# A change to a kernel

A Trainium2 kernel in Tile for eight cores. Each change is traced through the code before it is run; then its result is given, and at the end why.

## The inputs

From the reference program:

~~~python
kernel_name = 'mk_decoder_postln_d1_seqx_r2_c735e5'
~~~

The reference program's inputs, by name, type and shape, before any split over the cores:

~~~text
x: bfloat16 [16, 224, 512]
ctx_1024: bfloat16 [16, 750, 512]
L0_attn_Wq: bfloat16 [32, 32]
L0_attn_Wk: bfloat16 [32, 32]
L0_attn_Wv: bfloat16 [32, 32]
L0_attn_Wu: bfloat16 [512, 512]
L0_attn_bu: bfloat16 [512]
L0_xattn_Wq: bfloat16 [512, 512]
L0_xattn_bq: bfloat16 [512]
L0_xattn_Wk: bfloat16 [512, 512]
L0_xattn_bk: bfloat16 [512]
L0_xattn_Wv: bfloat16 [512, 512]
L0_xattn_bv: bfloat16 [512]
L0_ffn_wf: bfloat16 [512, 512]
L0_ffn_uf: bfloat16 [512, 512]
L0_ffn_bf: bfloat16 [512]
L0_ffn_wi: bfloat16 [512, 512]
L0_ffn_ui: bfloat16 [512, 512]
L0_ffn_bi: bfloat16 [512]
L0_ffn_wc: bfloat16 [512, 512]
L0_ffn_uc: bfloat16 [512, 512]
L0_ffn_bc: bfloat16 [512]
L0_ffn_wo: bfloat16 [512, 512]
L0_ffn_uo: bfloat16 [512, 512]
L0_ffn_bo: bfloat16 [512]
L0_ffn_in_c: bfloat16 [512]
~~~

## The kernel

This version passes the check below.

~~~python
from contextlib import ExitStack
import concourse.bass as bass
import concourse.tile as tile
from concourse import mybir
from concourse.kernels.custom_comms.mesh import tile_mesh_alltoall_device
from concourse.libnrt import PhysicalAddress, get_dma_mask_from_physical, logical_to_physical_core_id
F32 = mybir.dt.float32
BF = mybir.dt.bfloat16
AF = mybir.ActivationFunctionType
ALU = mybir.AluOpType
AX = mybir.AxisListType
GROUPS = [list(range(8))]
NEG = -1.0e30
D = 512
B = 224
HB = 112
T2 = 750
NB = 28
NENG = 8
def to_rank0(arm):
    dst = logical_to_physical_core_id(arm.logical - arm.logical % 8, arm.node_id_4)
    mask = get_dma_mask_from_physical(arm.pa.phys, dst)
    eng = [e for e in range(16) if mask >> e & 1][:NENG]
    assert len(eng) == NENG
    pa = PhysicalAddress.from_phys(dst)
    return pa.pnc, pa.rid, sum(1 << e for e in eng)
def input_shard_spec():
    return {}
def kernel(tc, ins, outs):
    nc = tc.nc
    out = outs[0]
    pid = nc.partition_id()
    pe, dve, act, pool = nc.tensor, nc.vector, nc.scalar, nc.gpsimd
    with (
        tc.sbuf_pool(name="consts", bufs=1) as cp,
        tc.sbuf_pool(name="work", bufs=2) as wp,
        tc.psum_pool(name="ps_s", bufs=2) as ps_s,
        tc.psum_pool(name="ps_m", bufs=2) as ps_m,
        tc.psum_pool(name="ps_z", bufs=1) as ps_z,
    ):
        early = ExitStack()
        ep = early.enter_context(tc.sbuf_pool(name="early", bufs=1))
        x = ins["x"]
        ctx = ins["ctx_1024"]
        dma = nc.sync
        def sb(shape, name, dt=BF, **kw):
            return cp.tile(shape, dt, name=name, **kw)
        xT = [sb([128, 4, 240], f"xT{p}") for p in range(2)]
        xn = [sb([128, 2, D], f"xn{p}") for p in range(2)]
        cT = [ep.tile([128, 4, 752], BF, name=f"cT{p}") for p in range(2)]
        cn = [ep.tile([128, 6, D], BF, name=f"cn{p}") for p in range(2)]
        def load_x(p):
            row = pid + 8 * p
            dma.dma_start_transpose(
                out=xT[p][:, :, 0:B], in_=x[bass.ds(row, 1), :, :].rearrange("o b d -> (o b) d")
            )
            dma.dma_start(
                out=xn[p][0:HB], in_=x[bass.ds(row, 1), :, :].rearrange("o (h p) d -> (o p) h d", p=HB)
            )
            for h in range(2):
                dma.dma_start(out=xn[p][HB:HB + 1, h, :], in_=ins["L0_attn_bu"][:].unsqueeze(0))
        def load_ctx_t(p):
            src = ctx[bass.ds(pid + 8 * p, 1), :, :].rearrange("o b d -> (o b) d")
            dma.dma_start_transpose(out=cT[p][:, :, 0:736], in_=src[0:736, :])
            dma.dma_start_transpose(out=cT[p][:, :, 736:752], in_=src[734:750, :])
        def load_ctx_n(p):
            src = ctx[bass.ds(pid + 8 * p, 1), :, :].rearrange("o b d -> (o b) d")
            dma.dma_start(out=cn[p][:, 0:5, :], in_=src[0:640, :].rearrange("(k p) d -> p k d", p=128))
            dma.dma_start(out=cn[p][0:110, 5, :], in_=src[640:750, :])
        slot = {"L0_attn_Wu": "sA", "L0_ffn_wo": "sA", "L0_xattn_Wq": "sB", "L0_ffn_uo": "sB"}
        def load_wT(name):
            t = sb([128, 4, D], "T_" + name, tag=slot.get(name, "T_" + name))
            dma.dma_start_transpose(out=t[:], in_=ins[name][:, :])
            return t
        def load_w(name):
            t = sb([128, 4, D], "N_" + name, tag=slot.get(name, "N_" + name))
            dma.dma_start(out=t[:], in_=ins[name][:, :].rearrange("(k p) d -> p k d", p=128))
            return t
        def load_col(name):
            t = sb([128, 4], "C_" + name)
            with nc.allow_non_contiguous_dma(reason="small bias"):
                dma.dma_start(out=t[:], in_=ins[name][:].rearrange("(k p) -> p k", p=128))
            return t
        w3 = sb([32, 3, 32], "w3")
        load_x(0)
        for i, n in enumerate(("L0_attn_Wq", "L0_attn_Wk", "L0_attn_Wv")):
            nc.scalar.dma_start(out=w3[:, i, :], in_=ins[n][:, :])
        wuT = load_wT("L0_attn_Wu")
        wq = load_w("L0_xattn_Wq")
        wk = load_w("L0_xattn_Wk")
        bq = load_col("L0_xattn_bq")
        load_x(1)
        gb = [load_col("L0_ffn_b" + g) for g in "ifc"]
        inc = load_col("L0_ffn_in_c")
        load_ctx_t(0)
        x1s = [[sb([128, D], f"x1_{p}{i}") for i in range(2)] for p in range(2)]
        for p in range(2):
            for i in range(2):
                dma.dma_start(out=x1s[p][i][HB:HB + 1, :], in_=ins["L0_xattn_bv"][:].unsqueeze(0))
        load_ctx_n(0)
        wvT = load_wT("L0_xattn_Wv")
        gW = [load_wT("L0_ffn_w" + g) for g in "ifc"]
        gU = [load_wT("L0_ffn_u" + g) for g in "ifc"]
        load_ctx_n(1)
        bo = sb([1, D], "bo")
        dma.dma_start(out=bo[:], in_=ins["L0_ffn_bo"][:].unsqueeze(0))
        onesr = sb([1, 128], "onesr")
        dve.memset(onesr[:], 1.0)
        warm = sb([1, 8], "warm")
        act.activation(warm[:], onesr[:, 0:8], AF.Exp)
        ident = sb([128, 128], "ident")
        pool.memset(ident[:], 0.0)
        pool.affine_select(out=ident[:], in_=ident[:], pattern=[[-1, 128]], base=0, channel_multiplier=1,
                           compare_op=ALU.not_equal, fill=1.0)
        id4 = sb([32, 4, 32], "id4")
        dve.memset(id4[:], 0.0)
        dve.tensor_copy(id4[:], ident[0:32, 0:32].unsqueeze(1).to_broadcast([32, 4, 32]))
        maskS = sb([HB, 4, HB], "maskS")
        dve.memset(maskS[:], 0.0)
        pool.affine_select(out=maskS[:], in_=maskS[:], pattern=[[0, 4], [-1, HB]], base=0, channel_multiplier=1,
                           compare_op=ALU.is_ge, fill=NEG)
        oh = sb([128, 4, 128], "oh")
        dve.memset(oh[:], 0.0)
        for r in range(4):
            pool.affine_select(out=oh[32 * r:32 * r + 32], in_=oh[32 * r:32 * r + 32], pattern=[[-1, 4], [0, 128]],
                               base=0, channel_multiplier=1, compare_op=ALU.not_equal, fill=1.0)
        identb = sb([128, 128], "identb")
        pool.memset(identb[:], 0.0)
        pool.affine_select(out=identb[:], in_=identb[:], pattern=[[-1, 128]], base=0, channel_multiplier=1,
                           compare_op=ALU.not_equal, fill=1.0)
        pool.affine_select(out=identb[:, 0:HB], in_=identb[:, 0:HB], pattern=[[0, HB]], base=-HB, channel_multiplier=1,
                           compare_op=ALU.not_equal, fill=1.0)
        mhalf = sb([128, 2], "mhalf", F32)
        dve.memset(mhalf[:], -0.5)
        xo, qT, yT, PT0, PT1, q2T, UT, nm = [], [], [], [], [], [], [], []
        for p in range(2):
            xo.append(ep.tile([HB, 2, 16, 33], BF, name=f"xo{p}"))
            dve.memset(xo[p][:, :, :, 32:33], 1.0)
            dve.memset(xT[p][:, :, B:240], 0.0)
            qT.append(sb([128, 4, 240], f"qT{p}"))
            dve.memset(qT[p][:, :, B:240], 0.0)
            PT0.append(ep.tile([HB, 2, 16, 128], BF, name=f"PT0{p}"))
            dve.memset(PT0[p][:, :, :, HB:128], 0.0)
            PT1.append(sb([HB, 16, 128], f"PT1{p}"))
            dve.memset(PT1[p][:, :, HB:128], 0.0)
            nm.append(sb([HB, 2, 4, 32], f"nm{p}"))
            dve.memset(nm[p][:], 0.0)
            for lst, nme in ((yT, "yT"), (q2T, "q2T"), (UT, "UT")):
                ts = []
                for i in range(2):
                    t = sb([128, 4, 128], f"{nme}{p}{i}")
                    dve.memset(t[:, :, HB:128], 0.0)
                    ts.append(t)
                lst.append(ts)
        zi = [0]
        def misc(name, dt=F32, n=512, z=False):
            if z:
                zi[0] ^= 1
                return ps_z.tile([128, n], dt, name=name, tag=f"Z{zi[0]}")
            return ps_m.tile([128, n], dt, name=name, tag="misc")
        def stile(name):
            return ps_s.tile([128, 2, 512], F32, name=name, tag="S")
        wqr = sb([32, 4, 32], "wqr")
        dve.tensor_copy(wqr[:], w3[:, 0, :].unsqueeze(1).to_broadcast([32, 4, 32]))
        aq = sb([128, 128], "aq")
        wv4 = sb([128, 128], "wv4")
        dve.memset(aq[:], 0.0)
        dve.memset(wv4[:], 0.0)
        pt = misc("pa")
        pe.matmul(pt[:, 0:32], lhsT=wqr[:].rearrange("p r c -> p (r c)"), rhs=w3[:, 1, :], start=True, stop=True)
        for r in range(4):
            q = slice(32 * r, 32 * r + 32)
            (dve.tensor_scalar if r % 2 else lambda o, i, s, _, __: act.activation(o, i, AF.Copy, scale=s))(
                aq[q, q], pt[q, 0:32], float(D) ** -0.5, None, ALU.mult)
        pt = misc("pv")
        pe.matmul(pt[:, 0:32], lhsT=id4[:].rearrange("p r c -> p (r c)"), rhs=w3[:, 2, :], start=True, stop=True)
        for r in range(4):
            q = slice(32 * r, 32 * r + 32)
            dve.tensor_copy(wv4[q, q], pt[q, 0:32])
        wvu = sb([128, 4, D], "wvu")
        def fold_self():
            for g in range(4):
                pt = misc("pvu", z=True)
                pe.matmul(pt[:], lhsT=wv4[:], rhs=wuT[:, g, :], start=True, stop=True)
                act.copy(wvu[:, g, :], pt[:])
                yield
        wa = sb([128, 4, D], "wa")
        bqk = sb([128, 4], "bqk", F32)
        def fold_xattn():
            for dc in range(4):
                pt = misc("pwa", z=True)
                for k in range(4):
                    pe.matmul(pt[:], lhsT=wq[:, k, dc * 128:dc * 128 + 128], rhs=wk[:, k, :], start=(k == 0), stop=(k == 3))
                act.copy(wa[:, dc, :], pt[:])
                yield
            pt = misc("pbq", z=True)
            for dc in range(4):
                for k in range(4):
                    pe.matmul(pt[:, dc:dc + 1], lhsT=wk[:, k, dc * 128:dc * 128 + 128], rhs=bq[:, k:k + 1],
                              start=(k == 0), stop=(k == 3))
            dve.tensor_copy(bqk[:], pt[:, 0:4])
        gbs = sb([128, 3, 4], "gbs", F32)
        GS = (2.0, 2.0, 4.0)
        def prep_gates():
            for q in range(3):
                pool.tensor_scalar(gbs[:, q, :], gb[q][:], GS[q], None, ALU.mult)
            dve.tensor_scalar(gU[2][:], gU[2][:], 2.0, None, ALU.mult)
        last_pow = {}
        def layernorm(dst, src, tag):
            st = wp.tile([HB, 6], F32, name="st_" + tag)
            mv = wp.tile([HB, 2], F32, name="mv_" + tag)
            rs = wp.tile([HB, 1], F32, name="rs_" + tag)
            dve.bn_stats(st[:], src)
            dve.bn_aggr(mv[:], st[:])
            dve.tensor_scalar(rs[:], mv[:, 1:2], 1e-5, None, ALU.add)
            last_pow[tag] = pool.tensor_tensor(rs[:], rs[:], mhalf[0:HB, 0:1], ALU.pow)
            if tag == "a":
                dve.tensor_scalar(dst, src, mv[:, 0:1], rs[:], ALU.subtract, ALU.mult)
            else:
                nb = wp.tile([HB, 1], F32, name="nb_" + tag)
                dve.scalar_tensor_tensor(nb[:], mv[:, 0:1], -1.0, rs[:], ALU.mult, ALU.mult)
                act.activation(dst, src, AF.Identity, bias=nb[:], scale=rs[:])
        snd = [sb([128, 8, 4, NB], f"snd{p}", tag=f"snd{p}") for p in range(2)]
        rcv = [sb([128, 8, 4, NB], f"rcv{p}") for p in range(2)]
        def self_attention(p, z):
            pool.tensor_copy(xo[p][:, :, :, 0:32], xn[p][0:HB].rearrange("p i (h c) -> p i h c", c=32))
            for gg in range(2):
                pt = misc("pq", z=z)
                for g2 in range(2):
                    pe.matmul(pt[:, g2 * B:(g2 + 1) * B], lhsT=aq[:], rhs=xT[p][:, gg * 2 + g2, 0:B], start=True, stop=True)
                act.copy(qT[p][:, gg * 2:gg * 2 + 2, 0:B], pt[:, 0:2 * B].rearrange("p (g b) -> p g b", g=2))
                yield
            nmp = wp.tile([HB, 2, 4, 4], F32, name="nmp")
            nmT = wp.tile([128, 2, HB], BF, name="nmT")
            def row_max(ib, jb, u):
                S = stile("S")
                diag = ib == jb
                if diag:
                    for r2 in range(2):
                        pe.matmul(S[:, r2, 0:448], lhsT=ident[0:HB, :], rhs=maskS[:].rearrange("p g j -> p (g j)"),
                                  start=True, stop=False, skip_group_check=True)
                for g in range(4):
                    for r2 in range(2):
                        q = slice(32 * (2 * u + r2), 32 * (2 * u + r2) + 32)
                        pe.matmul(S[:, r2, g * HB:(g + 1) * HB],
                                  lhsT=qT[p][q, g, ib * HB:ib * HB + 128],
                                  rhs=xT[p][q, g, jb * HB:(jb + 1) * HB],
                                  start=(not diag and g == 0), stop=True, skip_group_check=True)
                sv = S[0:HB, :, 0:448].rearrange("p r (g j) -> p r g j", g=4)
                dst = nm[p][:, 0, 2 * u:2 * u + 2, 0:4] if ib == 0 else nmp[:, jb, 2 * u:2 * u + 2, :]
                dve.tensor_reduce(dst, sv, axis=AX.X, op=ALU.max, negate=True)
            def max_T(ib):
                if ib:
                    dve.tensor_tensor(nm[p][:, 1, :, 0:4], nmp[:, 0], nmp[:, 1], ALU.min)
                ptb = misc("pnm", BF, 1024, z=z)
                pe.transpose(ptb[:, 0:HB], nm[p][:, ib].rearrange("p r g -> p (r g)"), ident[0:HB, 0:HB])
                dve.tensor_copy(nmT[:, ib, :], ptb[:, 0:HB])
            def exps(ib, jb, u):
                S = stile("S2")
                for g in range(4):
                    for r2 in range(2):
                        q = slice(32 * (2 * u + r2), 32 * (2 * u + r2) + 32)
                        pe.matmul(S[:, r2, g * HB:(g + 1) * HB],
                                  lhsT=xT[p][q, g, jb * HB:jb * HB + 128],
                                  rhs=qT[p][q, g, ib * HB:(ib + 1) * HB],
                                  start=(g == 0), stop=False, skip_group_check=True)
                    for r2 in range(2):
                        q = slice(32 * (2 * u + r2), 32 * (2 * u + r2) + 32)
                        pe.matmul(S[:, r2, g * HB:(g + 1) * HB], lhsT=oh[q, g, :], rhs=nmT[q, ib, :],
                                  start=False, stop=True, skip_group_check=True)
                sv = S[0:HB, :, 0:448].rearrange("p r (g j) -> p r g j", g=4)
                if jb == 0:
                    dst = PT0[p][:, ib, 8 * u:8 * u + 8, 0:HB]
                else:
                    dst = PT1[p][:, 8 * u:8 * u + 8, 0:HB]
                act.activation(dst.rearrange("p (r g) i -> p r g i", r=2), sv, AF.Exp)
                if ib == jb:
                    pool.affine_select(out=dst, in_=dst, pattern=[[0, 8], [1, HB]], base=0, channel_multiplier=-1,
                                       compare_op=ALU.is_ge, fill=0.0)
            def values(ib):
                Y = stile("Y")
                for r in range(4):
                    for g in range(4):
                        h, q = 4 * g + r, 4 * r + g
                        o = Y[:, h // 8, (h % 8) * 33:(h % 8) * 33 + 33]
                        first = r == 0 and g in (0, 2)
                        pe.matmul(o, lhsT=PT0[p][:, ib, q, :], rhs=xo[p][:, 0, h, :],
                                  start=first, stop=(ib == 0), skip_group_check=True)
                        if ib:
                            pe.matmul(o, lhsT=PT1[p][:, q, :], rhs=xo[p][:, 1, h, :],
                                      start=False, stop=True, skip_group_check=True)
                yv = Y[0:HB, :, 0:264].rearrange("p t (h c) -> p t h c", c=33)
                rec = wp.tile([HB, 2, 8], F32, name="rec")
                dve.reciprocal(rec[:], yv[:, :, :, 32])
                yn = wp.tile([HB, 2, 8, 32], BF, name="yn")
                dve.tensor_tensor(yn[:], yv[:, :, :, 0:32], rec[:].unsqueeze(3).to_broadcast([HB, 2, 8, 32]), ALU.mult)
                ptb = misc("pyt", BF, 1024, z=z)
                ynf = yn[:].rearrange("p t h c -> p (t h c)")
                for g in range(4):
                    pe.transpose(ptb[:, g * HB:(g + 1) * HB], ynf[:, g * 128:(g + 1) * 128], ident[0:HB, 0:HB])
                act.copy(yT[p][ib][:, :, 0:HB], ptb[:, 0:4 * HB].rearrange("p (g b) -> p g b", g=4))
            row_max(0, 0, 0)
            yield
            row_max(0, 0, 1)
            yield
            row_max(1, 1, 0)
            max_T(0)
            yield
            row_max(1, 1, 1)
            yield
            exps(0, 0, 0)
            yield
            row_max(1, 0, 0)
            yield
            exps(0, 0, 1)
            yield
            row_max(1, 0, 1)
            yield
            max_T(1)
            values(0)
            yield
            for jb in (1, 0):
                for u in range(2):
                    exps(1, jb, u)
                    yield
            values(1)
            yield
        def out_proj(p, ib, z):
            pt = misc("po", z=z)
            pe.matmul(pt[:], lhsT=identb[0:HB + 1, :], rhs=xn[p][0:HB + 1, ib, :], start=True, stop=False)
            for g in range(4):
                pe.matmul(pt[:], lhsT=yT[p][ib][:, g, :], rhs=wvu[:, g, :], start=False, stop=(g == 3))
            layernorm(x1s[p][ib][0:HB, :], pt[0:HB, :], "a")
        def cross_attention(p, ib):
            x1 = x1s[p][ib]
            x1T = wp.tile([128, 4, HB], BF, name="x1T")
            ptb = misc("pxt", BF, 1024)
            for k in range(4):
                pe.transpose(ptb[:, k * HB:(k + 1) * HB], x1[0:HB, k * 128:(k + 1) * 128], ident[0:HB, 0:HB])
            act.copy(x1T[:], ptb[:, 0:4 * HB].rearrange("p (k b) -> p k b", k=4))
            yield
            pt = misc("pq2")
            for dc in range(4):
                for k in range(4):
                    pe.matmul(pt[:, dc * HB:(dc + 1) * HB], lhsT=wa[:, k, dc * 128:(dc + 1) * 128], rhs=x1T[:, k, :],
                              start=(k == 0), stop=(k == 3))
            qt = q2T[p][ib]
            dve.tensor_tensor(qt[:, :, 0:HB], pt[:, 0:4 * HB].rearrange("p (k b) -> p k b", k=4),
                              bqk[:].unsqueeze(2).to_broadcast([128, 4, HB]), ALU.add)
            yield
            S = stile("Sx")
            for k in range(4):
                pe.matmul(S[:, 0, :], lhsT=qt[:, k, :], rhs=cT[p][:, k, 0:512], start=(k == 0), stop=(k == 3), skip_group_check=True)
                pe.matmul(S[:, 1, 0:224], lhsT=qt[:, k, :], rhs=cT[p][:, k, 512:736], start=(k == 0), stop=(k == 3), skip_group_check=True)
                pe.matmul(S[:, 1, 224:238], lhsT=qt[:, k, :], rhs=cT[p][:, k, 738:752], start=False, stop=(k == 3), skip_group_check=True)
            sv = S[0:HB].rearrange("p t j -> p (t j)")[:, 0:T2]
            nmx = wp.tile([HB, 1], F32, name="nmx")
            dve.tensor_reduce(nmx[:], sv, axis=AX.X, op=ALU.max, negate=True)
            P = wp.tile([HB, 768], BF, name="P")
            sm = wp.tile([HB, 1], F32, name="sm")
            act.activation(P[:, 0:T2], sv, AF.Exp, bias=nmx[:], accum_out=sm[:])
            rr = wp.tile([HB, 1], F32, name="rr")
            dve.reciprocal(rr[:], sm[:])
            dve.tensor_scalar(P[:, 0:T2], P[:, 0:T2], rr[:], None, ALU.mult)
            yield
            ptb = misc("pR", BF, 1024)
            for c in range(6):
                w = 128 if c < 5 else 110
                pe.transpose(ptb[0:w, c * HB:(c + 1) * HB], P[:, c * 128:c * 128 + w], ident[0:HB, 0:HB])
            PT2 = wp.tile([128, 6, HB], BF, name="PT2")
            dve.tensor_copy(PT2[:, 0:3, :], ptb[:, 0:3 * HB].rearrange("p (k b) -> p k b", k=3))
            act.copy(PT2[:, 3:5, :], ptb[:, 3 * HB:5 * HB].rearrange("p (k b) -> p k b", k=2))
            dve.tensor_copy(PT2[0:110, 5, :], ptb[0:110, 5 * HB:6 * HB])
            yield
            pt = misc("pu")
            for dc in range(4):
                for c in range(6):
                    w = 128 if c < 5 else 110
                    pe.matmul(pt[:, dc * HB:(dc + 1) * HB], lhsT=cn[p][0:w, c, dc * 128:(dc + 1) * 128], rhs=PT2[0:w, c, :],
                              start=(c == 0), stop=(c == 5))
            act.copy(UT[p][ib][:, :, 0:HB], pt[:, 0:4 * HB].rearrange("p (g b) -> p g b", g=4))
            yield
            pt = misc("pxo")
            pe.matmul(pt[:], lhsT=identb[0:HB + 1, :], rhs=x1[0:HB + 1, :], start=True, stop=False)
            for k in range(4):
                pe.matmul(pt[:], lhsT=UT[p][ib][:, k, :], rhs=wvT[:, k, :], start=False, stop=(k == 3))
            x2 = wp.tile([HB, D], BF, name="x2")
            layernorm(x2[:], pt[0:HB, :], "b")
            yield
            ptb = misc("px2", BF, 1024)
            for k in range(4):
                pe.transpose(ptb[:, k * HB:(k + 1) * HB], x2[:, k * 128:(k + 1) * 128], ident[0:HB, 0:HB])
            act.copy(snd[p][:, 4 * ib:4 * ib + 4].rearrange("p s k b -> p k s b"),
                     ptb[:, 0:4 * HB].rearrange("p (k s b) -> p k s b", k=4, s=4))
            yield
        def exchange(p):
            tc.hold_ready_signals(GROUPS, last_pow["b"].ins)
            tile_mesh_alltoall_device(
                tc,
                rcv[p][:].rearrange("p r k b -> p r (k b)"),
                snd[p][:].rearrange("p r k b -> p r (k b)"),
                replica_groups=GROUPS,
            )
        XP = [sb([128, 2, 6, 8, NB], f"XP{p}") for p in range(2)]
        def gate_inputs(p, th):
            n = 4 * NB
            ts = slice(4 * th, 4 * th + 4)
            for hf in range(2):
                for q in range(3):
                    pt = misc("pg")
                    for o2 in range(2):
                        oc = 2 * hf + o2
                        for k in range(4):
                            pe.matmul(pt[:, o2 * n:(o2 + 1) * n], lhsT=gW[q][:, k, oc * 128:(oc + 1) * 128],
                                      rhs=rcv[p][:, ts, k, :], start=(k == 0), stop=(k == 3))
                    if q == 1:
                        for o2 in range(2):
                            act.activation(XP[p][:, hf, q * 2 + o2, ts, :].rearrange("p t b -> p (t b)"), pt[:, o2 * n:(o2 + 1) * n],
                                           AF.Identity, bias=gbs[:, q, 2 * hf + o2:2 * hf + o2 + 1], scale=GS[q])
                    else:
                        dve.scalar_tensor_tensor(
                            XP[p][:, hf, q * 2:q * 2 + 2, ts, :].rearrange("p o t b -> p o (t b)"),
                            pt[:, 0:2 * n].rearrange("p (o n) -> p o n", o=2), GS[q],
                            gbs[:, q, 2 * hf:2 * hf + 2].unsqueeze(2).to_broadcast([128, 2, n]), ALU.mult, ALU.add)
                    yield
        state = {}
        def scan_init():
            for hf in range(2):
                G = wp.tile([128, 4, 2, NB], F32, name=f"G{hf}")
                sbf = wp.tile([128, 2, NB], BF, name=f"sb{hf}")
                src = inc[:, 2 * hf:2 * hf + 2].unsqueeze(2).to_broadcast([128, 2, NB])
                dve.tensor_scalar(G[:, 3], src, 2.0, None, ALU.mult)
                dve.tensor_scalar(sbf[:], src, 2.0, None, ALU.mult)
                state[hf] = (G, sbf)
        def scan(p):
            for t in range(8):
                Z = [ps_z.tile([128, 512], F32, name=f"Zs{hf}", tag=f"Z{hf}")[:, 0:6 * NB].rearrange("p (q b) -> p q b", b=NB)
                     for hf in range(2)]
                for hf in range(2):
                    pe.matmul(Z[hf], lhsT=ident[:], rhs=XP[p][:, hf, :, t, :], start=True, stop=False, skip_group_check=True)
                def mm(hf, ks):
                    for q in range(3):
                        for o2 in range(2):
                            oc = 2 * hf + o2
                            for k in ks:
                                pe.matmul(Z[hf][:, q * 2 + o2, :], lhsT=gU[q][:, k, oc * 128:(oc + 1) * 128],
                                          rhs=state[k // 2][1][:, k % 2, :], start=False, stop=(k == 3), skip_group_check=True)
                mm(0, (0, 1))
                mm(1, (0, 1))
                mm(0, (2, 3))
                mm(1, (2, 3))
                for hf in range(2):
                    G = state[hf][0]
                    act.activation(G[:, 0:3], Z[hf].rearrange("p (q o) b -> p q o b", q=3), AF.Tanh, scale=0.25)
                    ab = wp.tile([128, 2, 2, NB], F32, name=f"ab{hf}")
                    dve.scalar_tensor_tensor(ab[:].rearrange("p q o b -> p (q o b)"), G[:, 0:2].rearrange("p q o b -> p (q o b)"), 1.0,
                                             G[:, 2:4].rearrange("p q o b -> p (q o b)"), ALU.add, ALU.mult)
                    Gn = wp.tile([128, 4, 2, NB], F32, name=f"G{hf}")
                    sbf = wp.tile([128, 2, NB], BF, name=f"sb{hf}")
                    dve.scalar_tensor_tensor(sbf[:], ab[:, 1], 0.5, ab[:, 0], ALU.mult, ALU.add)
                    dve.scalar_tensor_tensor(Gn[:, 3], ab[:, 1], 0.5, ab[:, 0], ALU.mult, ALU.add)
                    state[hf] = (Gn, sbf)
                yield
        rp = {}
        def repack(p):
            rp[p] = sb([128, 4, 8, NB], f"rp{p}", tag=f"snd{1 - p}")
            pool.tensor_copy(rp[p][:], rcv[p][:].rearrange("p t k b -> p k t b"))
        def seq(*gens):
            for g in gens:
                yield from g
        def call(f, *a):
            f(*a)
            yield
        def run(*pairs, until=None):
            live = [[g, n] for g, n in pairs]
            while live:
                if until:
                    for _ in range(until[1]):
                        next(until[0], None)
                for e in list(live):
                    for _ in range(e[1]):
                        if next(e[0], live) is live:
                            live.remove(e)
                            break
        head = self_attention(0, False)
        for _ in range(4):
            next(head)
        run((head, 1), (seq(fold_self(), fold_xattn()), 1))
        filler = self_attention(1, True)
        run(
            (seq(call(out_proj, 0, 0, False), cross_attention(0, 0)), 1),
            (seq(call(out_proj, 0, 1, False), cross_attention(0, 1)), 1),
            until=(filler, 2),
        )
        exchange(0)
        load_ctx_t(1)
        woT = load_wT("L0_ffn_wo")
        uoT = load_wT("L0_ffn_uo")
        prep_gates()
        scan_init()
        for _ in gate_inputs(0, 0):
            pass
        def second():
            yield from filler
            a = seq(call(out_proj, 1, 0, False), cross_attention(1, 0))
            b = seq(call(out_proj, 1, 1, False), cross_attention(1, 1))
            for _ in a:
                yield
                if next(b, a) is a:
                    break
                yield
            yield from b
            exchange(1)
            yield
            yield from gate_inputs(1, 0)
            yield from gate_inputs(1, 1)
        run((scan(0), 1), (gate_inputs(0, 1), 2), (second(), 3))
        H = []
        def rows(rt, k):
            return rp[rt // 2][:, k, (rt % 2) * 4:(rt % 2) * 4 + 4, :].rearrange("p t b -> p (t b)")
        def out_pre():
            repack(0)
            repack(1)
            H.extend(stile("H") for _ in range(2))
            yield
            for rt in range(4):
                hv = H[rt // 2][0:HB, rt % 2, :]
                pe.matmul(hv, lhsT=onesr[:, 0:HB], rhs=bo[:], start=True, stop=False, skip_group_check=True)
                for k in range(4):
                    pe.matmul(hv, lhsT=rows(rt, k), rhs=woT[:, k, :], start=False, stop=False, skip_group_check=True)
                    if k % 2:
                        yield
        run((scan(1), 1), (out_pre(), 1))
        early.close()
        with tc.sbuf_pool(name="outp", bufs=1) as op:
            every = op.tile([HB, 4, 8, D], BF, name="every")
            c4 = sb([128, 4, 4, NB], "c4")
            for hf in range(2):
                dve.tensor_scalar(c4[:, 2 * hf:2 * hf + 2], state[hf][0][:, 3].unsqueeze(2).to_broadcast([128, 2, 4, NB]), 0.5,
                                  None, ALU.mult)
            with tc.collective(replica_groups=GROUPS, shared_outs=[every[:]], sems=4) as cc:
                for rt in range(4):
                    hv = H[rt // 2][0:HB, rt % 2, :]
                    for k in range(4):
                        pe.matmul(hv, lhsT=c4[:, k].rearrange("p t b -> p (t b)"), rhs=uoT[:, k, :],
                                  start=False, stop=(k == 3), skip_group_check=True)
                    hh = wp.tile([HB, D], BF, name="hh")
                    act.activation(hh[:], hv, AF.Tanh)
                    yp = misc("yp")
                    for k in range(4):
                        pe.matmul(yp[0:HB, k * 128:(k + 1) * 128], lhsT=rows(rt, k), rhs=ident[:],
                                  start=(k == 0), stop=False, skip_group_check=True)
                    pe.matmul(yp[0:HB, :], lhsT=ident[0:HB, 0:HB], rhs=hh[:], start=False, stop=True, skip_group_check=True)
                    fin = wp.tile([HB, D], BF, name=f"fin{rt}")
                    layernorm(fin[:], yp[0:HB, :], "c")
                    for arm in tc.SwitchCoreId([mybir.EngineType.Pool, mybir.EngineType.SP]):
                        rank = arm.logical % 8
                        to, rid, mask = to_rank0(arm)
                        cc.remote_dma(every[:, rt, rank], fin[:], remote_sem=cc.sems[rt], pid=to, routing_id=rid,
                                      dma_engine_mask=mask)
                        if rank == 0:
                            cc.wait_inc(cc.sems[rt], 8 * NENG, acquire=[every[:, rt]])
                            for t4 in range(4):
                                dma.dma_start(
                                    out=out[rt * 4 + t4, :, :].rearrange("(r b) d -> b r d", b=NB),
                                    in_=every[t4 * NB:(t4 + 1) * NB, rt],
                                )
~~~

## The check

Each version is built for the chip and then run in the instruction-level simulator with its race detector on. The run must end, and the outputs must be finite and agree with the reference within bounds. A version can fail by a data race, a semaphore race, a deadlock, NaN or inf, wrong values, a read of memory that it has not written, or a refusal by the build. The simulator fills memory that was never written with NaN and refuses most reads of bytes that still belong to an earlier tile. Tile gives a tile its slot at its first write; tiles of one tag take their slots in the order in which the code first writes them, while other ready work may be reordered; a deadlock over slots is found when the kernel is built.

## Change 1, to the kernel above

~~~diff
--- before.py
+++ after.py
@@ -402,9 +402,9 @@
                 replica_groups=GROUPS,
             )
         XP = [sb([128, 2, 6, 8, NB], f"XP{p}") for p in range(2)]
-        def gate_inputs(p, th):
-            n = 4 * NB
-            ts = slice(4 * th, 4 * th + 4)
+        def gate_inputs(p, t0, t1):
+            n = (t1 - t0) * NB
+            ts = slice(t0, t1)
             for hf in range(2):
                 for q in range(3):
                     pt = misc("pg")
@@ -438,16 +438,17 @@
                      for hf in range(2)]
                 for hf in range(2):
                     pe.matmul(Z[hf], lhsT=ident[:], rhs=XP[p][:, hf, :, t, :], start=True, stop=False, skip_group_check=True)
-                def mm(hf, ks):
-                    for q in range(3):
+                def mm(hf, ks, qs=range(3)):
+                    for q in qs:
                         for o2 in range(2):
                             oc = 2 * hf + o2
                             for k in ks:
                                 pe.matmul(Z[hf][:, q * 2 + o2, :], lhsT=gU[q][:, k, oc * 128:(oc + 1) * 128],
                                           rhs=state[k // 2][1][:, k % 2, :], start=False, stop=(k == 3), skip_group_check=True)
                 mm(0, (0, 1))
-                mm(1, (0, 1))
+                mm(1, (0, 1), (0,))
                 mm(0, (2, 3))
+                mm(1, (0, 1), (1, 2))
                 mm(1, (2, 3))
                 for hf in range(2):
                     G = state[hf][0]
@@ -458,7 +459,8 @@
                     Gn = wp.tile([128, 4, 2, NB], F32, name=f"G{hf}")
                     sbf = wp.tile([128, 2, NB], BF, name=f"sb{hf}")
                     dve.scalar_tensor_tensor(sbf[:], ab[:, 1], 0.5, ab[:, 0], ALU.mult, ALU.add)
-                    dve.scalar_tensor_tensor(Gn[:, 3], ab[:, 1], 0.5, ab[:, 0], ALU.mult, ALU.add)
+                    if p == 0 or t < 7:
+                        dve.scalar_tensor_tensor(Gn[:, 3], ab[:, 1], 0.5, ab[:, 0], ALU.mult, ALU.add)
                     state[hf] = (Gn, sbf)
                 yield
         rp = {}
@@ -498,7 +500,7 @@
         uoT = load_wT("L0_ffn_uo")
         prep_gates()
         scan_init()
-        for _ in gate_inputs(0, 0):
+        for _ in gate_inputs(0, 0, 2):
             pass
         def second():
             yield from filler
@@ -512,15 +514,15 @@
             yield from b
             exchange(1)
             yield
-            yield from gate_inputs(1, 0)
-            yield from gate_inputs(1, 1)
-        run((scan(0), 1), (gate_inputs(0, 1), 2), (second(), 3))
+            yield from gate_inputs(1, 0, 2)
+        run((scan(0), 1), (seq(gate_inputs(0, 2, 4), gate_inputs(0, 4, 8)), 3), (second(), 3))
         H = []
         def rows(rt, k):
             return rp[rt // 2][:, k, (rt % 2) * 4:(rt % 2) * 4 + 4, :].rearrange("p t b -> p (t b)")
         def out_pre():
             repack(0)
             repack(1)
+            pool.tensor_scalar(uoT[:], uoT[:], 0.5, None, ALU.mult)
             H.extend(stile("H") for _ in range(2))
             yield
             for rt in range(4):
@@ -530,38 +532,74 @@
                     pe.matmul(hv, lhsT=rows(rt, k), rhs=woT[:, k, :], start=False, stop=False, skip_group_check=True)
                     if k % 2:
                         yield
-        run((scan(1), 1), (out_pre(), 1))
+            for rt in range(2):
+                residual(rt)
+                yield
+        Y = []
+        def residual(rt):
+            yp = misc("yp", z=rt > 1)
+            Y.append(yp)
+            for k in range(4):
+                pe.matmul(yp[0:HB, k * 128:(k + 1) * 128], lhsT=rows(rt, k), rhs=ident[:],
+                          start=(k == 0), stop=False, skip_group_check=True)
+        run((scan(1), 1), (seq(gate_inputs(1, 2, 4), gate_inputs(1, 4, 8)), 3), (out_pre(), 1))
         early.close()
         with tc.sbuf_pool(name="outp", bufs=1) as op:
             every = op.tile([HB, 4, 8, D], BF, name="every")
-            c4 = sb([128, 4, 4, NB], "c4")
-            for hf in range(2):
-                dve.tensor_scalar(c4[:, 2 * hf:2 * hf + 2], state[hf][0][:, 3].unsqueeze(2).to_broadcast([128, 2, 4, NB]), 0.5,
-                                  None, ALU.mult)
+            mvs, rss, fins = [], [], []
+            def top(rt):
+                hv = H[rt // 2][0:HB, rt % 2, :]
+                nh = 2 if rt == 0 else 1
+                w = D // nh
+                cs = [slice(i * w, i * w + w) for i in range(nh)]
+                for h in range(2):
+                    for c in cs:
+                        for k in (2 * h, 2 * h + 1):
+                            pe.matmul(hv[:, c], lhsT=state[h][1][:, k % 2, :].unsqueeze(1).to_broadcast([128, 4, NB]),
+                                      rhs=uoT[:, k, c], start=False, stop=(k == 3), skip_group_check=True)
+                if rt > 1:
+                    residual(rt)
+                hh = wp.tile([HB, D], BF, name="hh")
+                st = wp.tile([HB, nh, 6], F32, name=f"st_c{nh}")
+                for i, c in enumerate(cs):
+                    act.activation(hh[:, c], hv[:, c], AF.Tanh)
+                    pe.matmul(Y[rt][0:HB, c], lhsT=ident[0:HB, 0:HB], rhs=hh[:, c], start=False, stop=True, skip_group_check=True)
+                    dve.bn_stats(st[:, i, :], Y[rt][0:HB, c])
+                mv = wp.tile([HB, 2], F32, name=f"mv_c{rt}")
+                rs = wp.tile([HB, 1], F32, name=f"rs_c{rt}")
+                dve.bn_aggr(mv[:], st[:].rearrange("p h s -> p (h s)"))
+                dve.tensor_scalar(rs[:], mv[:, 1:2], 1e-5, None, ALU.add)
+                pool.tensor_tensor(rs[:], rs[:], mhalf[0:HB, 0:1], ALU.pow)
+                mvs.append(mv)
+                rss.append(rs)
+            def normalise(rt):
+                fin = wp.tile([HB, D], BF, name=f"fin{rt}")
+                nb = wp.tile([HB, 1], F32, name=f"nb_c{rt}")
+                c = 256 if rt == 0 else D
+                dve.scalar_tensor_tensor(nb[:], mvs[rt][:, 0:1], -1.0, rss[rt][:], ALU.mult, ALU.mult)
+                act.activation(fin[:, 0:c], Y[rt][0:HB, 0:c], AF.Identity, bias=nb[:], scale=rss[rt][:])
+                if c < D:
+                    dve.tensor_scalar(fin[:, c:D], Y[rt][0:HB, c:D], mvs[rt][:, 0:1], rss[rt][:], ALU.subtract, ALU.mult)
+                fins.append(fin)
+            def store(rt, rs, src):
+                for t4 in range(4):
+                    dma.dma_start(
+                        out=out[rt * 4 + t4, rs.start * NB:rs.stop * NB, :].rearrange("(r b) d -> b r d", b=NB),
+                        in_=src[t4 * NB:(t4 + 1) * NB],
+                    )
             with tc.collective(replica_groups=GROUPS, shared_outs=[every[:]], sems=4) as cc:
+                top(0)
                 for rt in range(4):
-                    hv = H[rt // 2][0:HB, rt % 2, :]
-                    for k in range(4):
-                        pe.matmul(hv, lhsT=c4[:, k].rearrange("p t b -> p (t b)"), rhs=uoT[:, k, :],
-                                  start=False, stop=(k == 3), skip_group_check=True)
-                    hh = wp.tile([HB, D], BF, name="hh")
-                    act.activation(hh[:], hv, AF.Tanh)
-                    yp = misc("yp")
-                    for k in range(4):
-                        pe.matmul(yp[0:HB, k * 128:(k + 1) * 128], lhsT=rows(rt, k), rhs=ident[:],
-                                  start=(k == 0), stop=False, skip_group_check=True)
-                    pe.matmul(yp[0:HB, :], lhsT=ident[0:HB, 0:HB], rhs=hh[:], start=False, stop=True, skip_group_check=True)
-                    fin = wp.tile([HB, D], BF, name=f"fin{rt}")
-                    layernorm(fin[:], yp[0:HB, :], "c")
+                    if rt < 3:
+                        top(rt + 1)
+                    normalise(rt)
                     for arm in tc.SwitchCoreId([mybir.EngineType.Pool, mybir.EngineType.SP]):
                         rank = arm.logical % 8
-                        to, rid, mask = to_rank0(arm)
-                        cc.remote_dma(every[:, rt, rank], fin[:], remote_sem=cc.sems[rt], pid=to, routing_id=rid,
-                                      dma_engine_mask=mask)
-                        if rank == 0:
-                            cc.wait_inc(cc.sems[rt], 8 * NENG, acquire=[every[:, rt]])
-                            for t4 in range(4):
-                                dma.dma_start(
-                                    out=out[rt * 4 + t4, :, :].rearrange("(r b) d -> b r d", b=NB),
-                                    in_=every[t4 * NB:(t4 + 1) * NB, rt],
-                                )
+                        if rank:
+                            to, rid, mask = to_rank0(arm)
+                            cc.remote_dma(every[:, rt, rank], fins[rt][:], remote_sem=cc.sems[rt], pid=to, routing_id=rid,
+                                          dma_engine_mask=mask)
+                        else:
+                            store(rt, slice(0, 1), fins[rt][:].unsqueeze(1))
+                            cc.wait_inc(cc.sems[rt], 7 * NENG, acquire=[every[:, rt]])
+                            store(rt, slice(1, 8), every[:, rt, 1:8])
~~~

### Trace

1. The diff, hunk by hunk.
- `gate_inputs(p, t0, t1)`: `n` is 56 or 112, `ts = slice(t0, t1)`. It touches tag "misc", `XP`, `rcv`.
- `mm` gains `qs`; the four calls become five, on the `Z0` and `Z1` banks.
- `Gn[:, 3]` is skipped at p=1, t=7.
- The first gate call covers steps 0-1. The rest move into the two `run` calls, three per round.
- `out_pre` scales `uoT` by 0.5 on Pool, and `residual(0)`, `residual(1)` take "misc" tiles.
- `c4` goes; `top`, `normalise`, `store`, new `wp` tags, and `Y[2]`, `Y[3]` on the Z tags come in.
- Rank 0 stores its own `fin`; the wait falls to `7 * NENG`.

2. Is each `XP` step written before `scan` reads it? `gate_inputs` yields six times. For p=0, steps 0-1 are written before the run. Round 1 runs t=0, then three pieces of (2,4). Round 2 runs t=1, then the other three. Round 3 reads t=2, already complete. Rounds 3 and 4 make the six pieces of (4,8), and round 5 reads t=4. For p=1, `yield from gate_inputs(1, 0, 2)` ends inside the first run, which lasts until every generator ends, and the second run repeats the schedule. Each read comes later in code than its write, so Tile orders it.

3. Shapes for t0=2, t1=4: `rcv[p][:, ts, k, :]` is [128, 2, 28], giving 56 columns. Output columns `o2 * n` reach 112, or 224 for four steps, inside a 512-column bank. `XP[..., ts, :]` flattens because t has stride 28. The bias broadcast uses the same `n`. These agree.

4. `mm` reordered: Z[0] gets q 0-2 with k 0,1, then k 2,3. Z[1] gets q=0 with k 0,1, then q 1,2 with k 0,1, then all with k 2,3. Every pair (q, k) occurs once. The identity matmul with `start=True` sets the bits for all 168 columns before any of them, and the two groups are in different banks. Sums are unchanged up to order.

5. Does anything read the skipped `Gn[:, 3]`? After p=1, t=7 there is no further scan step, and the reader `c4` is removed. `top` reads `state[h][1]`, the `sbf`, which is still written. At p=0, t=7 the write stays, and scan(1) t=0 needs it for `G[:, 2:4]`. The last `Gn` is never written, so it never takes a slot.

6. Values: the old code put `0.5 * G[:, 3]` in bf16 against `uoT`. The new one uses `sbf`, the bf16 of the same expression, against `uoT * 0.5`. Halving a normal bf16 is exact, so the products agree. `uoT` has no other reader, and the Pool scaling sits in code after its load and before `top`. Both operands are in SBUF, so Pool may touch them. K chunk k goes to `state[k // 2][1][:, k % 2]`, which the loops on `h` and `k` reproduce.

7. The stationary operand is `[128, 4, NB]` with a zero step in the middle dimension: 112 columns, partition stride normal. The Trainium skill's page on SBUF says that an operand takes its partitions from dim 0 and that every later dim is an element step, so a repeated read is expressible. 112 columns matches the 112 output partitions. Whether the builder accepts a three-dimensional `lhsT` is not in the printed lines; the passing kernel uses such patterns only for the moving side.

8. Can the "misc" tag deadlock? `Y[0]` and `Y[1]` take both slots and hold them until `normalise`. In `run`, gate pieces of p=1 end in round 4 (12 pieces, three per round). `out_pre` yields once, then eight times for the H chunks, so `residual(0)` comes in round 10 and `residual(1)` in round 11. All "pg" tiles come earlier, and no "misc" tile is requested afterwards, since rt 2 and 3 use `z=rt > 1`. `zi` toggles between those two calls, so they take Z0 and Z1 separately. The last `Zs` readers are the scan's tanh, traced before. No cycle forms.

9. PSUM bits: `residual` starts at k=0, clearing its bank; k 1-3 overwrite clear columns and set bits. The `hh` matmuls add with `start=False`. Nothing starts a group there between. H groups keep the `bo` start from `out_pre`, and halves of `hv` for rt=0 accumulate onto set bits. H uses four banks, misc two, Z two: eight in all, as before.

10. Same-bank traffic in `top(0)`: PE writes `Y[0]` half 1 while `bn_stats` reads half 0, and ACT and DVE both read `Y[0]` in `normalise(0)`. The Trainium skill's PSUM page warns that two engines in one bank and quadrant collide, read against read included. Are these ordered? Tile orders any same-bank pair from two engines within one tensor, at bank level rather than by address. The split reads of "pR" in `cross_attention` show that same tracking at work between ACT and DVE.

11. Statistics: `st` for rt=0 is [112, 2, 6], each half from 256 columns, flattened to 12 for `bn_aggr`; both halves have equal counts. For the others, nh=1 gives 6. Tag "st_c1" has three tiles on two slots, each freed by its `bn_aggr`. `mvs[rt]` and `rss[rt]` have a tag per rt, and the pow result survives until `normalise(rt)`, although `top(rt + 1)` runs between. `hh` has four tiles on two slots; its reader is the identity matmul in the same `top`.

12. Space: c4 frees 896 bytes, the old four statistics tags 256 at 32-byte padding. The new ones need 128 + 64 + 3 × 256 = 960. The total falls by 192 bytes.

13. Semaphores at the tail. Ranks 1-7 each send one remote DMA per rt on eight engines, so `cc.sems[rt]` reaches 56 at rank 0. The wait is `7 * NENG` = 56; the old 64 counted rank 0's own eight. One semaphore serves one rt, so no other increment can meet the wait.

14. Does rank 0 read `every[:, rt, 0]`, now unwritten? Its second store takes `every[:, rt, 1:8]`, exactly the seven slots sent. Its own rows come from `fins[rt]` as [112, 1, 512]; slices [28, 1, 512] match output rows 0-28, and [28, 7, 512] match rows 28-224. The output is covered once.

15. How the collective waits for peers' ready signals is not printed, and rank 0 now issues no `remote_dma`. That leaves an unseen point but no printed fault. The senders still wait for rank 0's `every`, declared in `shared_outs`.

16. Names: `residual`, `Y`, `mvs` and `fins` exist before they are called. `last_pow["c"]` had no reader.

17. Weighing: no certain or possible failure was reached. The riskiest new access is the rank-0 split of `every` with the reduced count, closed by `if rank:` together with `7 * NENG` and `every[:, rt, 1:8]`. The zero-step `lhsT` remains the main residual doubt, as a possible build refusal. The forecast is that the version passes.

Verdict before the run: it passes the check (chance of passing: 77 in 100).

### Result

The version was refused by the build.

~~~text
AssertionError: matmul: the stationary operand (lhsT) lowers to [[56, 128], [0, 4], [1, 28]], which must be a [K, M] pattern with exactly one free dimension (got 3 dims including the partition dim); slice or rearrange lhsT so its free dims merge (the compiler back end: "RHS AP can only have one free dimension")
~~~

## Trying a fix

Step 7 left the zero-step `lhsT` as a doubt; the build refuses it. In the message, `[56, 128]` is the partition dimension: `sbf` holds 2 × 28 elements per row. `[0, 4]` is the broadcast that `top` adds, and `[1, 28]` is NB. A step of 0 cannot merge with the 28 columns, so two free dimensions remain where one is allowed. Dropping `c4` set this off. A repair can supply the four copies as 112 adjacent columns. A bf16 `c4` filled from both `sbf` tiles does so once for all four `rt`, and keeps the halving in `uoT`. Placed in "outp", it shares the range that "early" gave up. The other stationary operands of the tail, `rows` and `ident`, already merge to one free dimension.

~~~diff
--- before.py
+++ after.py
@@ -547,4 +547,7 @@
         with tc.sbuf_pool(name="outp", bufs=1) as op:
             every = op.tile([HB, 4, 8, D], BF, name="every")
+            c4 = op.tile([128, 4, 4, NB], BF, name="c4")
+            for hf in range(2):
+                dve.tensor_copy(c4[:, 2 * hf:2 * hf + 2], state[hf][1][:].unsqueeze(2).to_broadcast([128, 2, 4, NB]))
             mvs, rss, fins = [], [], []
             def top(rt):
@@ -556,5 +559,5 @@
                     for c in cs:
                         for k in (2 * h, 2 * h + 1):
-                            pe.matmul(hv[:, c], lhsT=state[h][1][:, k % 2, :].unsqueeze(1).to_broadcast([128, 4, NB]),
+                            pe.matmul(hv[:, c], lhsT=c4[:, k].rearrange("p t b -> p (t b)"),
                                       rhs=uoT[:, k, c], start=False, stop=(k == 3), skip_group_check=True)
                 if rt > 1:
~~~

`c4[:, k]` has steps 28 and 1 and merges to 112 columns; chunk k is half `k // 2`, row `k % 2`, as before. The copy stays bf16, so no value changes. "outp" grows to 32768 + 896 = 33664 bytes, below the 44928 of the "early" tiles, so the peak should not rise. What remains is what the refusal hid: the unwritten last `Gn`, the 12-wide `bn_aggr` and rank 0 sending nothing. A pass is the likelier end. Chance of passing: 80 in 100.

The patched version was refused by the build.

~~~text
ValueError: After the barrier signal I-2874 (kernel.py:593), a core can reach the end of the program without waiting for the barrier (by arm 4 of any switch_core_id). On that path, issue one of the tc.collective's transfers or signals, or call its wait_entry_barrier.
~~~

### A second try, on top of the first

The first try's cause stands: the refusal over `lhsT` is gone, and one it hid now shows. The barrier signal I-2874 comes from `kernel.py:593`, likely the `with tc.collective(...)` line. "Arm 4" is likely the arm with `rank` 0; the other arms issue `cc.remote_dma`. Before the change every rank sent for each `rt`. Under `if rank:`, rank 0 only stores and calls `cc.wait_inc`, which declares a count and waits for no barrier. Step 15 saw that rank 0 sends nothing, but found no fault. The message accepts one transfer on that path, so only the send at `rt == 0` has to return. Its eight engines raise `cc.sems[0]` to 64, so that count returns too; the other three stay at 56. Of the two cures the message offers, this one uses only a call already printed.

~~~diff
--- before.py
+++ after.py
@@ -599,10 +599,10 @@
                     for arm in tc.SwitchCoreId([mybir.EngineType.Pool, mybir.EngineType.SP]):
                         rank = arm.logical % 8
-                        if rank:
+                        if rank or rt == 0:
                             to, rid, mask = to_rank0(arm)
                             cc.remote_dma(every[:, rt, rank], fins[rt][:], remote_sem=cc.sems[rt], pid=to, routing_id=rid,
                                           dma_engine_mask=mask)
-                        else:
+                        if rank == 0:
                             store(rt, slice(0, 1), fins[rt][:].unsqueeze(1))
-                            cc.wait_inc(cc.sems[rt], 7 * NENG, acquire=[every[:, rt]])
+                            cc.wait_inc(cc.sems[rt], (8 if rt == 0 else 7) * NENG, acquire=[every[:, rt]])
                             store(rt, slice(1, 8), every[:, rt, 1:8])
~~~

Every rank now issues a transfer at `rt == 0`, so each path should meet the entry barrier. The counts are 64, 56, 56 and 56, each equal to its increments. Rank 0 writes `every[:, 0, 0]`, which its stores never read, and still stores its own rows from `fins[0]`. The doubts are whether one transfer covers the whole path and whether the simulator finds a fault that no build has reached, such as the unwritten last `Gn`. Chance of passing: 82 in 100.

The patched version passed the check.

The pass confirms both patches together. The restored self-send was not tested apart from `c4`, and nothing was run on a chip. The patch cures both faults for the check. It gives up a part of the change: rank 0 again sends itself rows that it never reads, and its first store of `every` waits for 64, not 56. The first patch also brings back a `c4`, which the change had dropped. The header of the second try's hunk puts the `for arm` line at 599, so line 593 is the `with tc.collective(...)` line. Only an arm with `rank` 0 issues no transfer, so arm 4 must be such an arm.

## Why change 1 failed

The rule comes from the first message: after merging, a matmul's stationary operand, outside `perf_mode=DoubleRow`, may have one free dim. Two free dims with counts above 1, as here, merge only if the outer step equals the inner step times its count. Before the change `c4` held four real copies of each chunk, so its rearranged slice met that rule.

The repaired kernel showed a second rule, from the second message: after a collective's barrier signal, every core's path needs a wait for that barrier before the program ends. A transfer, a signal or a call of `wait_entry_barrier` supplies it. The announced count of `cc.wait_inc` does not. Rank 0's own `cc.remote_dma` had met this rule before the change, and `if rank:` took it away.

On a chip. The build refuses this version, so no program exists and nothing reaches a chip.

The trace in hindsight. Step 7 stood on the first fault and let it go. It said that a zero-step middle dimension makes a repeated read "expressible", resting on a page about partitions and element steps, which does not settle the matmul's limit on `lhsT`. It then noted that the passing kernel uses "such patterns only for the moving side", and step 17 treated that as mere doubt.

That contrast was the evidence. Every `lhsT` of the first kernel reduces to one free dim, while `rhs=rcv[p][:, ts, k, :]` keeps two. The kernel even materialises copies before a stationary use: `wqr` is filled by `tensor_copy` from a `to_broadcast`, then flattened, and the removed `c4` was filled by `tensor_scalar` from a `to_broadcast` too.

Step 17 also contradicted itself: it said that no possible failure was reached and then named this operand as a possible build refusal.

Step 15 stood on the second fault. It saw that rank 0 issues no `remote_dma`, called that "an unseen point but no printed fault", and looked at the senders, not at rank 0's own path. The second build refused on such a path. Step 13's count of 56 was right for the change as written; the patched version has 64 at `rt == 0` because one send returned.

The recount of step 8's rounds and step 12's 192 bytes holds.

To carry over. When a change feeds a matmul's `lhsT`, outside `perf_mode=DoubleRow`, straight from a broadcast or sliced tile, write out its [step, count] pairs and check that the free dims merge into one. A step of 0 outside a run of 28 cannot merge, so the copies must exist in memory. When a change takes a rank's sends out of a collective, check that its path still waits for the entry barrier.
